# A change to a kernel

A Trainium2 kernel in raw Bass for eight cores. Each change is traced through the code before it is run; then its result is given, and at the end why.

## The inputs

From the reference program:

~~~python
kernel_name = 'mk_seq_postln_d1_jaxref_1024_cbb286'
def setup_inputs(seed: int = 0):
    np.random.seed(seed)
    _w = jnp.asarray
    def _L0_attn_setup():
        import jax, jax.numpy as jnp
        import numpy as np
        D_IN, W_POS = (1024, 128)
        POS2_, POS3_, SCR4_ = (144, 272, 403)
        B, S = (4, 4096)
        def _make_params():
            w_q = np.zeros((W_POS + 1, D_IN), dtype=np.float32)
            b_q = -np.ones(W_POS + 1, dtype=np.float32)
            for k in range(W_POS):
                w_q[k, POS3_ + k] = 2.0
            b_q[W_POS] = 1.0
            w_k = np.zeros((W_POS + 1, D_IN), dtype=np.float32)
            b_k = -np.ones(W_POS + 1, dtype=np.float32)
            for k in range(W_POS):
                w_k[k, POS2_ + k] = 2.0
            b_k[W_POS] = 0.0
            w_v = np.zeros((D_IN, D_IN), dtype=np.float32)
            b_v = np.zeros(D_IN, dtype=np.float32)
            b_v[SCR4_] = 1.0
            k_0 = np.zeros(W_POS + 1, dtype=np.float32)
            k_0[W_POS] = float(W_POS - 1)
            v_0 = np.zeros(D_IN, dtype=np.float32)
            return {k: jnp.asarray(v) for k, v in dict(w_q=w_q, b_q=b_q, w_k=w_k, b_k=b_k, w_v=w_v, b_v=b_v, k_0=k_0, v_0=v_0).items()}
        key = jax.random.key(seed)
        inp = {'x': jax.random.normal(key, (B, S, D_IN), dtype=jnp.float32)}
        inp.update(_make_params())
        return inp
    _L0_attn_in = _L0_attn_setup()
    def _L0_ffn_setup():
        import jax, jax.numpy as jnp
        import numpy as np
        ALPHA = 1.0
        key = jax.random.key(seed)
        ks = jax.random.split(key, 7)
        B, S, IN, OUT = (8, 8192, 1024, 1024)
        RANK, DDIM, UDIM = (4, 100, 50)
        return {'hidden_states': jax.random.normal(ks[0], (B, S, IN), dtype=jnp.float32), 'W': jax.random.normal(ks[1], (OUT, IN), dtype=jnp.float32) * 0.02, 'b': jax.random.normal(ks[2], (OUT,), dtype=jnp.float32) * 0.02, 'lora_down': jax.random.normal(ks[3], (RANK, DDIM), dtype=jnp.float32) * 0.1, 'lora_up': jax.random.normal(ks[4], (UDIM, RANK), dtype=jnp.float32) * 0.1, 'down_aux': jax.random.normal(ks[5], (DDIM, IN), dtype=jnp.float32) * 0.03, 'up_aux': jax.random.normal(ks[6], (OUT, UDIM), dtype=jnp.float32) * 0.03}
    _L0_ffn_in = _L0_ffn_setup()
    _d = {
        "L0_attn_x": _L0_attn_in["x"],
        "L0_attn_w_q": _L0_attn_in["w_q"],
        "L0_attn_b_q": _L0_attn_in["b_q"],
        "L0_attn_w_k": _L0_attn_in["w_k"],
        "L0_attn_b_k": _L0_attn_in["b_k"],
        "L0_attn_w_v": _L0_attn_in["w_v"],
        "L0_attn_b_v": _L0_attn_in["b_v"],
        "L0_attn_k_0": _L0_attn_in["k_0"],
        "L0_attn_v_0": _L0_attn_in["v_0"],
        "L0_ffn_W": _L0_ffn_in["W"],
        "L0_ffn_b": _L0_ffn_in["b"],
        "L0_ffn_lora_down": _L0_ffn_in["lora_down"],
        "L0_ffn_lora_up": _L0_ffn_in["lora_up"],
        "L0_ffn_down_aux": _L0_ffn_in["down_aux"],
        "L0_ffn_up_aux": _L0_ffn_in["up_aux"],
    }
    _x0 = _d["L0_attn_x"]
    _d["L0_attn_x"] = jax.random.normal(jax.random.fold_in(jax.random.key(seed), 1), (8, 2048, 1024), dtype=_x0.dtype)
    del _x0
    return _d
~~~

## The kernel

This version passes the check below. Parts that the changes do not touch are left out, as marked.

~~~python
import numpy as np
import concourse.bass as bass
import concourse.mybir as mybir
from concourse.bass_utils import run_bass_kernel_spmd
F32 = mybir.dt.float32
BF16 = mybir.dt.bfloat16
AX = mybir.AxisListType.X
OP = mybir.AluOpType
AF = mybir.ActivationFunctionType
S = 2048
D = 1024
NT = 16
ND = 8
EPS = 1e-5
WQ = 288
NS = 8
NWARM = 18
NFILL = 4
VU = ([(t, 0) for t in range(8)] + [(t, 1) for t in range(8)]
      + [(t, n) for t in range(8, NT) for n in range(2)])
VBANK = [u % 8 for u in range(16)] + [4 + u % 4 for u in range(16)]
VPREV = [max([p for p in range(u) if VBANK[p] == VBANK[u]], default=-1) for u in range(32)]
def build_nc():
    nc = bass.Bass("TRN2", target_bir_lowering=False)
    x_d = nc.dram_tensor("x", [S, D], F32, kind="ExternalInput")
    xP_d = nc.dram_tensor("xP", [16, 128, 1024], F32, kind="ExternalInput")
    wqkP_d = nc.dram_tensor("wqkP", [2, 128, 4 * WQ], F32, kind="ExternalInput")
    bcols_d = nc.dram_tensor("bcols", [128, 3], F32, kind="ExternalInput")
    wvP_d = nc.dram_tensor("wvP", [8, 128, 1024], F32, kind="ExternalInput")
    bvb_d = nc.dram_tensor("bvb", [128, D], F32, kind="ExternalInput")
    k0m_d = nc.dram_tensor("k0m", [128, 32], F32, kind="ExternalInput")
    k0e_d = nc.dram_tensor("k0e", [128, 164], F32, kind="ExternalInput")
    v0b_d = nc.dram_tensor("v0b", [128, D], F32, kind="ExternalInput")
    bb_d = nc.dram_tensor("bb", [128, D], F32, kind="ExternalInput")
    WT_d = nc.dram_tensor("WT", [D, D], F32, kind="ExternalInput")
    da_d = nc.dram_tensor("da", [100, D], F32, kind="ExternalInput")
    uaT_d = nc.dram_tensor("uaT", [50, D], F32, kind="ExternalInput")
    ldT_d = nc.dram_tensor("ldT", [100, 32], F32, kind="ExternalInput")
    lu_d = nc.dram_tensor("lu", [50, 32], F32, kind="ExternalInput")
    out_d = nc.dram_tensor("out", [S, D], F32, kind="ExternalOutput")
    sink_d = nc.dram_tensor("sink", [4, 512], F32, kind="Internal")
    top = [16512]
    def at(name, cols, dt, off):
        return nc.alloc_sbuf_tensor_at(name, [128, cols], dt, offset=off)
    def region(nbytes):
        off = top[0]
        top[0] += (nbytes + 31) // 32 * 32
        return off
    XT = at("XT", ND * S, BF16, region(ND * S * 2))
    WV = at("WV", ND * D, BF16, region(ND * D * 2))
    WQK = at("WQK", ND * WQ, BF16, region(ND * WQ * 2))
    o_stg = region(49152)
    STG = [at(f"stg{i}", 1024, F32, o_stg + i * 4096) for i in range(12)]
    PT = [at(f"pt{i}", S, BF16, o_stg + i * 4096) for i in range(4)]
    RING = [at(f"ring{i}", D, F32, o_stg + 16384 + i * 4096) for i in range(NS)]
    VH = at("VH", NT * D, BF16, region(NT * D * 2))
    QT = at("QT", S, BF16, region(S * 2))
    KT = at("KT", S, BF16, region(S * 2))
    KB = at("KB", S, BF16, region(S * 2))
    KE = at("KE", 512, BF16, region(1024))
    P = [at(f"p{i}", S, BF16, region(S * 2)) for i in range(2)]
    o_we = region(ND * D * 2)
    WEFF = at("WEFF", ND * D, BF16, o_we)
    WQS = at("WQS", ND * WQ, F32, o_we)
# ... lines 65 to 67 left out
    DAB = at("DAB", D, BF16, o_x1t)
    UAB = at("UAB", D, BF16, o_x1t + D * 2)
    BVB = at("BVB", D, F32, region(D * 4))
    V0B = at("V0B", D, F32, region(D * 4))
    BB = at("BB", D, F32, region(D * 4))
    VT = at("VT", D, F32, region(D * 4))
    AB = at("AB", D, BF16, region(D * 2))
    UB = at("UB", 512, BF16, region(1024))
    LDB = at("LDB", 32, BF16, region(64))
    LUB = at("LUB", 32, BF16, region(64))
    SK = at("SK", 512, F32, region(2048))
    WZ = at("WZ", 512, BF16, region(1024))
    K0M = at("K0M", 32, BF16, region(64))
    K0E = at("K0E", 164, BF16, region(352))
    QC = at("QC", 16, F32, region(64))
    BCOL = at("BCOL", 3, F32, region(32))
    EPSC = at("EPSC", 1, F32, region(32))
    M2 = at("M2", 32, F32, region(128))
    NM = at("NM", 16, F32, region(64))
    PS = at("PS", 16, F32, region(64))
    LACC = at("LACC", 16, F32, region(64))
    LS = at("LS", 16, F32, region(64))
    RLH = at("RLH", 16, F32, region(64))
    ST = at("ST", 24, F32, region(96))
    SQ = at("SQ", D, BF16, region(D * 2))
    SY = at("SY", 32, F32, region(128))
    SZ = at("SZ", 32, F32, region(128))
# ... lines 95 to 106 left out
    PB = nc.alloc_psum_tensor("PB", [128, 4096], F32)
    def bank(b, n=1):
        return PB[:, b * 512:(b + n) * 512]
    sem = nc.alloc_semaphore
    q_wqk = [sem(f"q_wqk{i}") for i in range(2)]
    q_xp = [sem(f"q_xp{i}") for i in range(16)]
    q_wv = [sem(f"q_wv{i}") for i in range(8)]
    q_bcol, q_bvb, q_v0b, q_bb, q_k0, q_srow, q_sk = (
        sem(n) for n in ("q_bcol", "q_bvb", "q_v0b", "q_bb", "q_k0", "q_srow", "q_sk"))
    t_kb, t_qc, v_kb, v_qc = (sem(n) for n in ("t_kb", "t_qc", "v_kb", "v_qc"))
    a_sq1, a_sq2, v_sy, v_sz = (sem(n) for n in ("a_sq1", "a_sq2", "v_sy", "v_sz"))
    q_lora, q_w = sem("q_lora"), sem("q_w")
# ... lines 119 to 121 left out
    q_out = [sem(f"q_out{i}") for i in range(NS)]
    t_qk, t_e2, t_sink, t_v, t_s = (sem(n) for n in ("t_qk", "t_e2", "t_sink", "t_v", "t_s"))
    t_lora, t_ct, t_pv, t_ffn = (sem(n) for n in ("t_lora", "t_ct", "t_pv", "t_ffn"))
    v_init, v_xp, v_wv, v_v, v_nm = (
        sem(n) for n in ("v_init", "v_xp", "v_wv", "v_v", "v_nm"))
    v_rl, v_y, v_weff, v_z, v_ag2 = (
        sem(n) for n in ("v_rl", "v_y", "v_weff", "v_z", "v_ag2"))
    a_wqk, a_wv, a_xp, a_qk, a_e2, a_sk, a_exp, a_ps = (
        sem(n) for n in ("a_wqk", "a_wv", "a_xp", "a_qk", "a_e2", "a_sk", "a_exp", "a_ps"))
    a_lora, a_ln1, a_r1, a_n1, a_x1b, a_ln2, a_r2, a_n2, a_out = (
        sem(n) for n in ("a_lora", "a_ln1", "a_r1", "a_n1", "a_x1b", "a_ln2", "a_r2", "a_n2",
                         "a_out"))
    v_mn1, v_mn2, v_out = (sem(n) for n in ("v_mn1", "v_mn2", "v_out"))
    g_dv, g_xb, g_vt, g_xs, g_x1, g_yb = (sem(n) for n in ("g_dv", "g_xb", "g_vt", "g_xs", "g_x1", "g_yb"))
    with nc.Block() as blk:
        @blk.sync
        def _(sy):
            def load_x(k, slot):
                sy.dma_start(STG[slot][:, :], xP_d[k, :, :]).then_inc(q_xp[k], 16)
            def load_wv(k, slot):
                sy.dma_start(STG[slot][:, :], wvP_d[k, :, :]).then_inc(q_wv[k], 16)
# ... lines 143 to 169 left out
            def store(k):
                sy.wait_ge(a_out, k + 1)
                sy.dma_start(out_d[k * 128:(k + 1) * 128, :],
                             RING[k % NS][:, :]).then_inc(q_out[k % NS], 16)
# ... lines 174 to 199 left out
        def _(te):
            def warm(n):
                for _ in range(n):
                    te.matmul(bank(7), WZ[:, 0:128], WZ[:, :], start=True, stop=True)
            def qk(sc):
                bq, bk = (2, 3) if sc % 2 == 1 else (0, 1)
                if sc == 0:
                    te.wait_ge(a_wqk, 2)
                    te.wait_ge(v_v, 10)
                elif sc == 1:
                    te.wait_ge(v_v, 12)
                elif sc == 2:
                    te.wait_ge(a_qk, 2)
                else:
                    te.wait_ge(v_xp, 8)
                    te.wait_ge(a_qk, 4)
                for c in range(ND):
                    rhs = XT[:, c * S + sc * 512:c * S + (sc + 1) * 512]
                    iq = te.matmul(bank(bq), WQK[:, c * WQ:c * WQ + 128], rhs,
                                   start=(c == 0), stop=(c == ND - 1))
                    ik = te.matmul(bank(bk), WQK[:, c * WQ + 128:c * WQ + 256], rhs,
                                   start=(c == 0), stop=(c == ND - 1))
                iq.then_inc(t_qk, 1)
                ik.then_inc(t_qk, 1)
            def vmm(u, c):
                t, n = VU[u]
                return te.matmul(bank(VBANK[u]),
                                 XT[:, c * S + t * 128:c * S + (t + 1) * 128],
                                 WV[:, c * D + n * 512:c * D + (n + 1) * 512],
                                 start=(c == 0), stop=(c == ND - 1))
            def vblocks(us, p):
                if p < 3:
                    for c in (2 * p, 2 * p + 1):
                        for u in us:
                            vmm(u, c)
                else:
                    for u in us:
                        vmm(u, 6)
                        vmm(u, 7).then_inc(t_v, 1)
            def vfirst():
                for p in range(4):
                    te.wait_ge(a_xp, p + 1)
                    te.wait_ge(v_wv, p + 1)
                    vblocks(range(0, 4), p)
                    if p < 3:
                        warm(NFILL)
                for p in range(4):
                    te.wait_ge(v_xp, p + 1)
                    vblocks(range(4, 8), p)
                for p in range(4):
                    te.wait_ge(a_wv, p + 1)
                    if p == 0:
                        for c in (0, 1):
                            for u in range(8, 12):
                                if c == 0:
                                    te.wait_ge(v_v, u - 7)
                                vmm(u, c)
                        for c in (0, 1):
                            for u in range(12, 16):
                                if c == 0:
                                    te.wait_ge(v_v, u - 7)
                                vmm(u, c)
                    else:
                        vblocks(range(8, 16), p)
            def vunit(u):
                te.wait_ge(v_v, VPREV[u] + 1)
                for c in range(ND):
                    ins = vmm(u, c)
                ins.then_inc(t_v, 1)
            def e2():
                te.wait_ge(a_xp, 8)
                te.wait_ge(v_xp, 8)
                te.wait_ge(v_v, 13)
                for c in range(ND):
                    for n in range(4):
                        ins = te.matmul(PB[32 * n:32 * n + 32, 2048:2560],
                                        WQK[:, c * WQ + 256:c * WQ + 288],
                                        XT[:, c * S + n * 512:c * S + (n + 1) * 512],
                                        start=(c == 0), stop=(c == ND - 1),
                                        tile_position=(0, 32 * n))
                ins.then_inc(t_e2, 1)
            def k_spread():
                te.wait_ge(a_e2, 1)
                te.wait_ge(q_k0, 32)
                te.wait_ge(v_v, 16)
                for n in range(4):
                    ins = te.matmul(bank(4 + n), K0E[32 * n:32 * n + 2, 32:160],
                                    KE[32 * n:32 * n + 2, :], start=True, stop=True,
                                    tile_position=(32 * n, 0))
                ins.then_inc(t_kb, 1)
            def q_columns():
                te.wait_ge(a_qk, 6)
                for m in range(4):
                    ins = te.matmul(bank(0)[:, 4 * m:4 * m + 4], KE[:, m * 128:(m + 1) * 128],
                                    K0E[:, 160:164], start=True, stop=True)
                ins.then_inc(t_qc, 1)
            def sinks():
                te.wait_ge(v_qc, 1)
                te.wait_ge(a_qk, 8)
                for n in range(4):
                    te.matmul(PB[32 * n:32 * n + 32, 512:1024], K0M[:, :],
                              QT[:, n * 512:(n + 1) * 512], start=True, stop=False,
                              tile_position=(0, 32 * n))
                for n in range(4):
                    ins = te.matmul(PB[32 * n:32 * n + 32, 512:1024], K0E[32 * n:32 * n + 2, 0:32],
                                    KE[32 * n:32 * n + 2, :], start=False, stop=True,
                                    tile_position=(32 * n, 32 * n))
                ins.then_inc(t_sink, 1)
            def lora():
                te.wait_ge(a_sk, 1)
                te.wait_ge(q_lora, 64)
                for h in range(2):
                    for n in range(2):
                        te.matmul(PB[32 * n:32 * n + 32, h * 512:(h + 1) * 512], LDB[0:100, :],
                                  DAB[0:100, h * 512:(h + 1) * 512], start=True, stop=True,
                                  tile_position=(0, 32 * n))
                for n in range(2):
                    ins = te.matmul(PB[32 * n:32 * n + 32, 1024:1536], LUB[0:50, :],
                                    UAB[0:50, n * 512:(n + 1) * 512], start=True, stop=True,
                                    tile_position=(0, 32 * n))
                ins.then_inc(t_lora, 1)
            def scores(j):
                te.wait_ge(a_exp, j) if j >= 1 else te.wait_ge(v_weff, 4)
                for n in range(4):
                    ins = te.matmul(bank(n), QT[:, j * 128:(j + 1) * 128],
                                    KT[:, n * 512:(n + 1) * 512], start=True, stop=True)
                ins.then_inc(t_s, 1)
            def ct(c):
                if c == 0:
                    te.wait_ge(a_lora, 1)
                elif 2 <= c < 4:
                    te.wait_ge(v_weff, c - 1)
                elif c == 4:
                    te.wait_ge(v_v, 32)
                elif c > 4:
                    te.wait_ge(v_weff, c)
                b = 2 * (c % 2) if c < 4 else 6
                for n in range(2):
                    ins = te.matmul(bank(b + n), AB[32 * n:32 * n + 4, c * 128:(c + 1) * 128],
                                    UB[32 * n:32 * n + 4, :], start=True, stop=True,
                                    tile_position=(32 * n, 0))
                ins.then_inc(t_ct, 1)
            def pv(i, n):
                if n == 0:
                    te.wait_ge(q_pt[i % 2], 16 * (i // 2 + 1))
                te.wait_ge(v_y, 2 * (i - 1) + n + 1) if i >= 1 else te.wait_ge(v_v, 31 + n)
                for c in range(NT):
                    ins = te.matmul(bank(4 + n), PT[i % 4][:, c * 128:(c + 1) * 128],
                                    VH[:, c * D + n * 512:c * D + (n + 1) * 512],
                                    start=(c == 0), stop=(c == NT - 1))
                ins.then_inc(t_pv, 1)
            def ffn(i, n):
                if n == 0:
                    te.wait_ge(q_x1t[i % 2], 16 * (i // 2 + 1))
                if i == 0:
                    te.wait_ge(v_weff, ND)
                else:
                    te.wait_ge(v_z, 2 * (i - 1) + n + 1)
                for c in range(ND):
                    ins = te.matmul(bank(6 + n), X1T[i % 4][:, c * 128:(c + 1) * 128],
                                    WEFF[:, c * D + n * 512:c * D + (n + 1) * 512],
                                    start=(c == 0), stop=(c == ND - 1))
                ins.then_inc(t_ffn, 1)
            def ffn_end():
                i = NT - 1
                te.wait_ge(v_y, 2 * i + 1)
                for q, dst in ((2, bank(7)[:, 0:256]), (3, bank(4)[:, 0:256])):
                    if q == 2:
                        te.wait_ge(v_z, 2 * (i - 1) + 2)
                    for c in range(ND):
                        ins = te.matmul(dst, X1T[i % 4][:, c * 128:(c + 1) * 128],
                                        WEFF[:, c * D + q * 256:c * D + (q + 1) * 256],
                                        start=(c == 0), stop=(c == ND - 1))
                    ins.then_inc(t_ffn, 1)
            te.wait_ge(v_init, 1)
            warm(NWARM)
            vfirst()
            qk(0)
            qk(1)
            e2()
            qk(2)
            k_spread()
            qk(3)
            q_columns()
            te.wait_ge(v_kb, 1)
            vunit(16)
            sinks()
            for u in range(17, 21):
                vunit(u)
            lora()
            vunit(21)
            ct(0)
            ct(1)
            vunit(22)
            ct(2)
            vunit(23)
            ct(3)
            vunit(24)
            scores(0)
            for u in range(25, 29):
                vunit(u)
            scores(1)
            for u in range(29, 32):
                vunit(u)
            for i in range(NT):
                if i + 2 < NT:
                    scores(i + 2)
                pv(i, 0)
                if i < 2:
                    ct(4 + 2 * i)
                pv(i, 1)
                if i < 2:
                    ct(5 + 2 * i)
                elif i < NT - 2:
                    ffn(i - 2, 0)
                    ffn(i - 2, 1)
            for i in range(NT - 4, NT - 1):
# ... lines 417 to 421 left out
        def _(ve):
            ve.memset(WZ[:, :], 0.0).then_inc(v_init, 1)
            ve.memset(EPSC[:, :], EPS / 4).then_inc(v_init, 1)
            def cast_wv(k):
# ... lines 426 to 431 left out
            def cast_x(k, slot):
                sc, p = divmod(k, 4)
                ve.wait_ge(q_xp[k], 16)
                ve.tensor_copy(
                    XT[:, :].rearrange("p (c w) -> p c w",
                                       c=ND)[:, 2 * p:2 * p + 2, sc * 512:(sc + 1) * 512],
                    STG[slot][:, :].rearrange("p (c w) -> p c w", c=2)).then_inc(v_xp, 1)
            def vevac(u):
                t, n = VU[u]
                ve.wait_ge(t_v, u + 1)
                ve.tensor_copy(VH[:, t * D + n * 512:t * D + (n + 1) * 512],
                               bank(VBANK[u])).then_inc(v_v, 1)
            def smax(j):
                ve.wait_ge(t_s, j + 1)
                ve.scalar_tensor_tensor(bank(0, 4), KB[:, :], QC[:, j:j + 1], bank(0, 4),
                                        OP.mult, OP.add)
                ve.drain()
                ve.reduce_max(M2[:, 2 * j:2 * j + 1], bank(0, 4), axis=AX)
                ve.drain()
                if j == 0:
                    ve.wait_ge(q_sk, 16)
                ve.tensor_reduce(NM[:, j:j + 1], M2[:, 2 * j:2 * j + 2], axis=AX, op=OP.max,
                                 negate=True).then_inc(v_nm, 1)
            def row_sum(j):
                ve.wait_ge(a_ps, j + 1)
                ve.tensor_scalar(LS[:, j:j + 1], LACC[:, j:j + 1], PS[:, j:j + 1], 2.0,
                                 OP.add, OP.mult)
                ve.drain()
                ve.reciprocal(RLH[:, j:j + 1], LS[:, j:j + 1]).then_inc(v_rl, 1)
            def y_half(i, n):
                sl = slice(n * 512, (n + 1) * 512)
                ve.wait_ge(t_pv, 2 * i + n + 1)
                if n == 0:
                    ve.wait_ge(g_xs, i + 1)
                ve.scalar_tensor_tensor(RING[i % NS][:, sl], bank(4 + n), RLH[:, i:i + 1],
                                        RING[i % NS][:, sl], OP.mult, OP.add,
                                        accum_out=SY[:, 2 * i + n:2 * i + n + 1]
                                        ).then_inc(v_y, 1)
            def mean1(i):
                ve.wait_ge(v_y, 2 * i + 2)
                ve.tensor_scalar(MN1[:, i:i + 1], SY[:, 2 * i:2 * i + 1],
                                 SY[:, 2 * i + 1:2 * i + 2], -1.0 / D,
                                 OP.add, OP.mult).then_inc(v_mn1, 1)
            def weff(c):
                ve.wait_ge(t_ct, c + 1)
                if c == 0:
                    ve.wait_ge(q_w, 128)
                ve.tensor_tensor(WEFF[:, c * D:(c + 1) * D],
                                 bank(2 * (c % 2) if c < 4 else 6, 2),
                                 WEFF[:, c * D:(c + 1) * D], OP.add).then_inc(v_weff, 1)
            def z_half(i, n):
                sl = slice(n * 512, (n + 1) * 512)
                ve.wait_ge(t_ffn, 2 * i + n + 1)
                if n == 0:
                    ve.wait_ge(g_yb, i + 1)
                ve.scalar_tensor_tensor(RING[i % NS][:, sl], bank(6 + n), 1.0,
                                        RING[i % NS][:, sl], OP.mult, OP.add,
                                        accum_out=SZ[:, 2 * i + n:2 * i + n + 1]
                                        ).then_inc(v_z, 1)
            def mean2(i):
                ve.wait_ge(v_z, 2 * i + 2)
                ve.tensor_scalar(MN2[:, i:i + 1], SZ[:, 2 * i:2 * i + 1],
                                 SZ[:, 2 * i + 1:2 * i + 2], -1.0 / D,
                                 OP.add, OP.mult).then_inc(v_mn2, 1)
            def z_end():
# ... lines 497 to 512 left out
                ve.tensor_scalar(RING[i % NS][:, 512:1024], RING[i % NS][:, 512:1024],
                                 MV2[:, 0:1], R2[:, i:i + 1],
                                 OP.subtract, OP.mult).then_inc(v_out, 1)
            for p in range(4):
                cast_wv(p)
# ... lines 518 to 521 left out
                vevac(u)
            for p in range(4):
                cast_x(12 + p, 8 + p)
            ve.wait_ge(t_kb, 1)
            ve.tensor_copy(KB[:, :], bank(4, 4)).then_inc(v_kb, 1)
            ve.wait_ge(t_qc, 1)
            ve.tensor_copy(QC[:, :].rearrange("p (n m) -> p m n", n=4),
                           bank(0)[:, 0:16].rearrange("p (m n) -> p m n", m=4)).then_inc(v_qc, 1)
            for u in range(16, 22):
                vevac(u)
            weff(0)
            weff(1)
            vevac(22)
            weff(2)
            vevac(23)
            weff(3)
            vevac(24)
            ve.wait_ge(v_qc, 1)
            smax(0)
            vevac(25)
            vevac(26)
            row_sum(0)
            vevac(27)
            vevac(28)
            smax(1)
            for u in range(29, 32):
                vevac(u)
            row_sum(1)
            for i in range(NT):
                if i + 2 < NT:
                    smax(i + 2)
                y_half(i, 0)
                if i < 2:
                    weff(4 + 2 * i)
                y_half(i, 1)
                mean1(i)
                if i + 2 < NT:
                    row_sum(i + 2)
                if i < 2:
                    weff(5 + 2 * i)
                elif i < NT - 2:
                    z_half(i - 2, 0)
                    z_half(i - 2, 1)
                    mean2(i - 2)
# ... lines 566 to 571 left out
        def _(ac):
            ac.preload_act_table_set("natural_log_exp_and_others")
            def cast_wqk(h):
                ac.wait_ge(q_wqk[h], 16)
                ac.activation(WQK[:, 4 * h * WQ:4 * (h + 1) * WQ],
                              WQS[:, 4 * h * WQ:4 * (h + 1) * WQ], AF.Copy).then_inc(a_wqk, 1)
# ... lines 578 to 584 left out
            def cast_x(k, slot):
                sc, p = divmod(k, 4)
                ac.wait_ge(q_xp[k], 16)
                ac.activation(
                    XT[:, :].rearrange("p (c w) -> p c w",
                                       c=ND)[:, 2 * p:2 * p + 2, sc * 512:(sc + 1) * 512],
                    STG[slot][:, :].rearrange("p (c w) -> p c w", c=2),
                    AF.Copy).then_inc(a_xp, 1)
            def qk_evac(sc):
                bq, bk = (2, 3) if sc % 2 == 1 else (0, 1)
                if sc == 0:
                    ac.wait_ge(q_bcol, 16)
                ac.wait_ge(t_qk, 2 * sc + 2)
                ac.activation(QT[:, sc * 512:(sc + 1) * 512], bank(bq), AF.Identity,
                              bias=BCOL[:, 0:1], scale=1.0).then_inc(a_qk, 1)
                ac.activation(KT[:, sc * 512:(sc + 1) * 512], bank(bk), AF.Identity,
                              bias=BCOL[:, 1:2], scale=1.0).then_inc(a_qk, 1)
            def pexp(j):
                ac.wait_ge(v_nm, j + 1)
                if j >= 2:
                    ac.wait_ge(q_pt[j % 2], 16 * (j // 2))
                ac.activation(P[j % 2][:, :], bank(0, 4), AF.Exp, bias=NM[:, j:j + 1], scale=1.0,
                              accum_out=LACC[:, j:j + 1]).then_inc(a_exp, 1)
                ac.activation(PS[:, j:j + 1], M2[:, 2 * j + 1:2 * j + 2], AF.Exp,
                              bias=NM[:, j:j + 1], scale=1.0).then_inc(a_ps, 1)
            def rstd1(i):
                ac.wait_ge(v_mn1, i + 1)
# ... lines 612 to 625 left out
            def x1b(i):
                ac.wait_ge(a_n1, i + 1)
                ac.activation(X1B[i % 2][:, :], RING[i % NS][:, :], AF.Identity,
                              bias=NM1[:, i:i + 1], scale=R1[:, i:i + 1]).then_inc(a_x1b, 1)
# ... lines 630 to 649 left out
            def norm2(i):
                ac.wait_ge(a_n2, i + 1)
                w = D if i < NT - 1 else 512
                ac.activation(RING[i % NS][:, 0:w], RING[i % NS][:, 0:w], AF.Identity,
                              bias=NM2[:, i:i + 1], scale=R2[:, i:i + 1]).then_inc(a_out, 1)
# ... lines 655 to 662 left out
            for sc in range(2):
                qk_evac(sc)
            ac.wait_ge(t_e2, 1)
            ac.activation(KE[:, :], bank(4), AF.Identity,
                          bias=BCOL[:, 2:3], scale=1.0).then_inc(a_e2, 1)
            for sc in range(2, 4):
                qk_evac(sc)
            ac.wait_ge(t_sink, 1)
            ac.activation(SK[:, :], bank(1), AF.Copy).then_inc(a_sk, 1)
            ac.wait_ge(a_sk, 1)
            ac.dma_start(sink_d[:, :], SK[0:128:32, :]).then_inc(q_srow, 16)
            ac.wait_ge(t_lora, 1)
            ac.activation(AB[0:64, :], PB[0:64, 0:1024], AF.Copy)
            ac.activation(UB[0:64, :], PB[0:64, 1024:1536], AF.Copy).then_inc(a_lora, 1)
            ac.wait_ge(q_srow, 16)
            ac.dma_start(M2[:, :].rearrange("p (j k) -> p j k", k=2)[:, :, 1],
                         sink_d.rearrange("n (j p) -> p (n j)", p=128),
                         allow_slow_non_contiguous=True).then_inc(q_sk, 16)
            pexp(0)
            pexp(1)
            ac.wait_ge(v_init, 2)
            for i in range(NT):
                if 3 <= i < NT - 1:
                    rstd2(i - 3)
# ... lines 687 to 698 left out
        def _(g):
            g.wait_ge(a_wqk, 2)
            g.wait_ge(v_xp, 8)
            g.wait_ge(a_xp, 8)
            g.dma_start(K0M[:, :], k0m_d[:, :]).then_inc(q_k0, 16)
            g.dma_start(K0E[:, :], k0e_d[:, :]).then_inc(q_k0, 16)
            g.dma_start(DAB[0:100, :], da_d[:, :]).then_inc(q_lora, 16)
            g.dma_start(UAB[0:50, :], uaT_d[:, :]).then_inc(q_lora, 16)
            g.dma_start(LDB[0:100, :], ldT_d[:, :]).then_inc(q_lora, 16)
            g.dma_start(LUB[0:50, :], lu_d[:, :]).then_inc(q_lora, 16)
            for c in range(ND):
                g.dma_start(WEFF[:, c * D:(c + 1) * D],
                            WT_d[c * 128:(c + 1) * 128, :]).then_inc(q_w, 16)
            g.wait_ge(q_sk, 16)
            for i in range(NS):
                g.dma_start(RING[i][:, :], x_d[i * 128:(i + 1) * 128, :]).then_inc(q_x[i], 16)
            def add_bv(i):
                g.wait_ge(q_x[i], 16)
                g.tensor_tensor(RING[i % NS][:, :], RING[i % NS][:, :], BVB[:, :],
                                OP.add).then_inc(g_xb, 1)
            def add_sink(i):
                add_bv(i)
# ... lines 721 to 751 left out
_NC_CACHE = {}
def pieces(a, blocks):
    v = a.reshape(blocks, 512, 4, 2, 128).transpose(0, 2, 4, 3, 1)
    return np.ascontiguousarray(v.reshape(blocks * 4, 128, 1024))
def kernel(**inp):
# ... lines 757 to 763 left out
    k0 = np.asarray(inp["L0_attn_k_0"], dtype=np.float32)
    v0 = np.asarray(inp["L0_attn_v_0"], dtype=np.float32)
    W = np.asarray(inp["L0_ffn_W"], dtype=np.float32)
# ... lines 767 to 773 left out
    wqkT[:, 128:256] = wk[:128].T
    wqkT[:, 256] = wk[128]
    wqkT[:, 257] = wq[128]
    bcols = np.zeros((128, 3), dtype=np.float32)
    bcols[:, 0] = bq[:128]
    bcols[:, 1] = bk[:128]
    bcols[0::32, 2] = bk[128]
    bcols[1::32, 2] = bq[128]
    k0m = np.zeros((128, 32), dtype=np.float32)
    k0m[:, 0] = k0[:128]
    k0e = np.zeros((128, 164), dtype=np.float32)
    k0e[1::32, 0] = k0[128]
    k0e[0::32, 32:160] = 1.0
    for n in range(4):
        k0e[32 * n + 1, 160 + n] = 1.0
    ldT = np.zeros((100, 32), dtype=np.float32)
    ldT[:, 0:4] = ld.T
    luT = np.zeros((50, 32), dtype=np.float32)
    luT[:, 0:4] = lu
    common = dict(
        wqkP=np.ascontiguousarray(
            wqkT.reshape(2, 4, 128, WQ).transpose(0, 2, 1, 3).reshape(2, 128, 4 * WQ)),
        bcols=bcols,
        wvP=pieces(wv, 2),
        bvb=np.ascontiguousarray(np.tile(bv[None, :], (128, 1))),
        k0m=k0m,
        k0e=k0e,
        v0b=np.ascontiguousarray(np.tile(v0[None, :], (128, 1))),
        bb=np.ascontiguousarray(np.tile(b[None, :], (128, 1))),
        WT=np.ascontiguousarray(W.T),
# ... lines 804 to 812 left out
    for core in range(8):
# ... lines 814 to 821 left out
~~~

## The check

Each version is built for the chip and then run in the instruction-level simulator with its race detector on. The run must end, and the outputs must be finite and agree with the reference within bounds. A version can fail by a data race, a semaphore race, a deadlock, NaN or inf, wrong values, a read of memory that it has not written, or a refusal by the build. The simulator fills memory that was never written with NaN and refuses most reads of bytes that still belong to an earlier tile.

## Change 1, to the kernel above

~~~diff
--- before.py
+++ after.py
@@ -18,18 +18,20 @@
 NFILL = 4
 VU = ([(t, 0) for t in range(8)] + [(t, 1) for t in range(8)]
       + [(t, n) for t in range(8, NT) for n in range(2)])
-VBANK = [u % 8 for u in range(16)] + [4 + u % 4 for u in range(16)]
+VBANK = [u % 8 for u in range(16)] + [4] + [4 + u % 4 for u in range(15)]
+VACT = (18, 19, 22, 23, 24, 25, 26, 27, 30, 31)
+VDONE = [sum((w in VACT) == (u in VACT) for w in range(u + 1)) for u in range(32)]
 VPREV = [max([p for p in range(u) if VBANK[p] == VBANK[u]], default=-1) for u in range(32)]
 def build_nc():
     nc = bass.Bass("TRN2", target_bir_lowering=False)
     x_d = nc.dram_tensor("x", [S, D], F32, kind="ExternalInput")
     xP_d = nc.dram_tensor("xP", [16, 128, 1024], F32, kind="ExternalInput")
     wqkP_d = nc.dram_tensor("wqkP", [2, 128, 4 * WQ], F32, kind="ExternalInput")
-    bcols_d = nc.dram_tensor("bcols", [128, 3], F32, kind="ExternalInput")
+    bcols_d = nc.dram_tensor("bcols", [128, 4], F32, kind="ExternalInput")
     wvP_d = nc.dram_tensor("wvP", [8, 128, 1024], F32, kind="ExternalInput")
     bvb_d = nc.dram_tensor("bvb", [128, D], F32, kind="ExternalInput")
-    k0m_d = nc.dram_tensor("k0m", [128, 32], F32, kind="ExternalInput")
-    k0e_d = nc.dram_tensor("k0e", [128, 164], F32, kind="ExternalInput")
+    k0m_d = nc.dram_tensor("k0m", [128, 2], F32, kind="ExternalInput")
+    pick_d = nc.dram_tensor("pick", [128, 132], F32, kind="ExternalInput")
     v0b_d = nc.dram_tensor("v0b", [128, D], F32, kind="ExternalInput")
     bb_d = nc.dram_tensor("bb", [128, D], F32, kind="ExternalInput")
     WT_d = nc.dram_tensor("WT", [D, D], F32, kind="ExternalInput")
@@ -38,7 +40,6 @@
     ldT_d = nc.dram_tensor("ldT", [100, 32], F32, kind="ExternalInput")
     lu_d = nc.dram_tensor("lu", [50, 32], F32, kind="ExternalInput")
     out_d = nc.dram_tensor("out", [S, D], F32, kind="ExternalOutput")
-    sink_d = nc.dram_tensor("sink", [4, 512], F32, kind="Internal")
     top = [16512]
     def at(name, cols, dt, off):
         return nc.alloc_sbuf_tensor_at(name, [128, cols], dt, offset=off)
@@ -75,12 +76,11 @@
     UB = at("UB", 512, BF16, region(1024))
     LDB = at("LDB", 32, BF16, region(64))
     LUB = at("LUB", 32, BF16, region(64))
-    SK = at("SK", 512, F32, region(2048))
     WZ = at("WZ", 512, BF16, region(1024))
-    K0M = at("K0M", 32, BF16, region(64))
-    K0E = at("K0E", 164, BF16, region(352))
+    K0M = at("K0M", 2, BF16, region(32))
+    PICK = at("PICK", 132, BF16, region(288))
     QC = at("QC", 16, F32, region(64))
-    BCOL = at("BCOL", 3, F32, region(32))
+    BCOL = at("BCOL", 4, F32, region(32))
     EPSC = at("EPSC", 1, F32, region(32))
     M2 = at("M2", 32, F32, region(128))
     NM = at("NM", 16, F32, region(64))
@@ -111,8 +111,8 @@
     q_wqk = [sem(f"q_wqk{i}") for i in range(2)]
     q_xp = [sem(f"q_xp{i}") for i in range(16)]
     q_wv = [sem(f"q_wv{i}") for i in range(8)]
-    q_bcol, q_bvb, q_v0b, q_bb, q_k0, q_srow, q_sk = (
-        sem(n) for n in ("q_bcol", "q_bvb", "q_v0b", "q_bb", "q_k0", "q_srow", "q_sk"))
+    q_bcol, q_bvb, q_v0b, q_bb, q_k0 = (
+        sem(n) for n in ("q_bcol", "q_bvb", "q_v0b", "q_bb", "q_k0"))
     t_kb, t_qc, v_kb, v_qc = (sem(n) for n in ("t_kb", "t_qc", "v_kb", "v_qc"))
     a_sq1, a_sq2, v_sy, v_sz = (sem(n) for n in ("a_sq1", "a_sq2", "v_sy", "v_sz"))
     q_lora, q_w = sem("q_lora"), sem("q_w")
@@ -122,12 +122,12 @@
     q_out = [sem(f"q_out{i}") for i in range(NS)]
     t_qk, t_e2, t_sink, t_v, t_s = (sem(n) for n in ("t_qk", "t_e2", "t_sink", "t_v", "t_s"))
     t_lora, t_ct, t_pv, t_ffn = (sem(n) for n in ("t_lora", "t_ct", "t_pv", "t_ffn"))
-    v_init, v_xp, v_wv, v_v, v_nm = (
-        sem(n) for n in ("v_init", "v_xp", "v_wv", "v_v", "v_nm"))
+    v_init, v_xp, v_wv, v_v, v_nm, v_sk, a_v = (
+        sem(n) for n in ("v_init", "v_xp", "v_wv", "v_v", "v_nm", "v_sk", "a_v"))
     v_rl, v_y, v_weff, v_z, v_ag2 = (
         sem(n) for n in ("v_rl", "v_y", "v_weff", "v_z", "v_ag2"))
-    a_wqk, a_wv, a_xp, a_qk, a_e2, a_sk, a_exp, a_ps = (
-        sem(n) for n in ("a_wqk", "a_wv", "a_xp", "a_qk", "a_e2", "a_sk", "a_exp", "a_ps"))
+    a_wqk, a_wv, a_xp, a_qk, a_e2, a_exp, a_ps = (
+        sem(n) for n in ("a_wqk", "a_wv", "a_xp", "a_qk", "a_e2", "a_exp", "a_ps"))
     a_lora, a_ln1, a_r1, a_n1, a_x1b, a_ln2, a_r2, a_n2, a_out = (
         sem(n) for n in ("a_lora", "a_ln1", "a_r1", "a_n1", "a_x1b", "a_ln2", "a_r2", "a_n2",
                          "a_out"))
@@ -261,18 +261,20 @@
                                 vmm(u, c)
                     else:
                         vblocks(range(8, 16), p)
+            def v_moved(u):
+                te.wait_ge(a_v if u in VACT else v_v, VDONE[u])
             def vunit(u):
-                te.wait_ge(v_v, VPREV[u] + 1)
+                v_moved(VPREV[u])
                 for c in range(ND):
                     ins = vmm(u, c)
                 ins.then_inc(t_v, 1)
             def e2():
                 te.wait_ge(a_xp, 8)
                 te.wait_ge(v_xp, 8)
-                te.wait_ge(v_v, 13)
+                te.wait_ge(v_v, 14)
                 for c in range(ND):
                     for n in range(4):
-                        ins = te.matmul(PB[32 * n:32 * n + 32, 2048:2560],
+                        ins = te.matmul(PB[32 * n:32 * n + 32, 2560:3072],
                                         WQK[:, c * WQ + 256:c * WQ + 288],
                                         XT[:, c * S + n * 512:c * S + (n + 1) * 512],
                                         start=(c == 0), stop=(c == ND - 1),
@@ -281,9 +283,9 @@
             def k_spread():
                 te.wait_ge(a_e2, 1)
                 te.wait_ge(q_k0, 32)
-                te.wait_ge(v_v, 16)
+                te.wait_ge(v_v, 17)
                 for n in range(4):
-                    ins = te.matmul(bank(4 + n), K0E[32 * n:32 * n + 2, 32:160],
+                    ins = te.matmul(bank(4 + n), PICK[32 * n:32 * n + 2, 4:132],
                                     KE[32 * n:32 * n + 2, :], start=True, stop=True,
                                     tile_position=(32 * n, 0))
                 ins.then_inc(t_kb, 1)
@@ -291,58 +293,68 @@
                 te.wait_ge(a_qk, 6)
                 for m in range(4):
                     ins = te.matmul(bank(0)[:, 4 * m:4 * m + 4], KE[:, m * 128:(m + 1) * 128],
-                                    K0E[:, 160:164], start=True, stop=True)
+                                    PICK[:, 0:4], start=True, stop=True)
                 ins.then_inc(t_qc, 1)
             def sinks():
-                te.wait_ge(v_qc, 1)
+                te.wait_ge(a_lora, 1)
                 te.wait_ge(a_qk, 8)
-                for n in range(4):
-                    te.matmul(PB[32 * n:32 * n + 32, 512:1024], K0M[:, :],
-                              QT[:, n * 512:(n + 1) * 512], start=True, stop=False,
-                              tile_position=(0, 32 * n))
-                for n in range(4):
-                    ins = te.matmul(PB[32 * n:32 * n + 32, 512:1024], K0E[32 * n:32 * n + 2, 0:32],
-                                    KE[32 * n:32 * n + 2, :], start=False, stop=True,
-                                    tile_position=(32 * n, 32 * n))
+                for j in range(NT):
+                    ins = te.matmul(bank(7)[:, j:j + 1], QT[:, j * 128:(j + 1) * 128],
+                                    K0M[:, 0:1], start=True, stop=True)
                 ins.then_inc(t_sink, 1)
             def lora():
-                te.wait_ge(a_sk, 1)
+                te.wait_ge(v_kb, 1)
                 te.wait_ge(q_lora, 64)
                 for h in range(2):
-                    for n in range(2):
-                        te.matmul(PB[32 * n:32 * n + 32, h * 512:(h + 1) * 512], LDB[0:100, :],
-                                  DAB[0:100, h * 512:(h + 1) * 512], start=True, stop=True,
-                                  tile_position=(0, 32 * n))
-                for n in range(2):
-                    ins = te.matmul(PB[32 * n:32 * n + 32, 1024:1536], LUB[0:50, :],
-                                    UAB[0:50, n * 512:(n + 1) * 512], start=True, stop=True,
-                                    tile_position=(0, 32 * n))
+                    for n in range(4):
+                        te.matmul(PB[32 * n:32 * n + 32, 2560 + h * 512:3072 + h * 512],
+                                  LDB[0:100, :], DAB[0:100, h * 512:(h + 1) * 512],
+                                  start=True, stop=True, tile_position=(0, 32 * n))
+                for n in range(4):
+                    ins = te.matmul(PB[32 * n:32 * n + 32, 3584:4096], LUB[0:50, :],
+                                    UAB[0:50, (n % 2) * 512:(n % 2 + 1) * 512],
+                                    start=True, stop=True, tile_position=(0, 32 * n))
                 ins.then_inc(t_lora, 1)
             def scores(j):
-                te.wait_ge(a_exp, j) if j >= 1 else te.wait_ge(v_weff, 4)
+                if j == 0:
+                    te.wait_ge(v_qc, 1)
+                else:
+                    te.wait_ge(a_exp, j)
+                if j in (1, 2):
+                    te.wait_ge(v_weff, 2 + 2 * j)
                 for n in range(4):
                     ins = te.matmul(bank(n), QT[:, j * 128:(j + 1) * 128],
                                     KT[:, n * 512:(n + 1) * 512], start=True, stop=True)
                 ins.then_inc(t_s, 1)
+            def ct_pair(p):
+                te.wait_ge(a_exp, 2 if p == 2 else 1)
+                if p == 1:
+                    te.wait_ge(v_weff, 2)
+                for g in range(4):
+                    c = 2 * p + g // 2
+                    ins = te.matmul(bank(g), AB[32 * g:32 * g + 4, c * 128:(c + 1) * 128],
+                                    UB[32 * g:32 * g + 4, :], start=True, stop=True,
+                                    tile_position=(32 * g, 0))
+                ins.then_inc(t_ct, 1)
             def ct(c):
-                if c == 0:
-                    te.wait_ge(a_lora, 1)
-                elif 2 <= c < 4:
-                    te.wait_ge(v_weff, c - 1)
-                elif c == 4:
-                    te.wait_ge(v_v, 32)
-                elif c > 4:
-                    te.wait_ge(v_weff, c)
-                b = 2 * (c % 2) if c < 4 else 6
+                if c == 6:
+                    v_moved(31)
+                    v_moved(28)
+                else:
+                    te.wait_ge(v_weff, 7)
                 for n in range(2):
-                    ins = te.matmul(bank(b + n), AB[32 * n:32 * n + 4, c * 128:(c + 1) * 128],
+                    ins = te.matmul(bank(6 + n), AB[32 * n:32 * n + 4, c * 128:(c + 1) * 128],
                                     UB[32 * n:32 * n + 4, :], start=True, stop=True,
                                     tile_position=(32 * n, 0))
                 ins.then_inc(t_ct, 1)
             def pv(i, n):
                 if n == 0:
                     te.wait_ge(q_pt[i % 2], 16 * (i // 2 + 1))
-                te.wait_ge(v_y, 2 * (i - 1) + n + 1) if i >= 1 else te.wait_ge(v_v, 31 + n)
+                if i >= 1:
+                    te.wait_ge(v_y, 2 * (i - 1) + n + 1)
+                else:
+                    v_moved(29)
+                    v_moved(31)
                 for c in range(NT):
                     ins = te.matmul(bank(4 + n), PT[i % 4][:, c * 128:(c + 1) * 128],
                                     VH[:, c * D + n * 512:c * D + (n + 1) * 512],
@@ -376,41 +388,39 @@
             vfirst()
             qk(0)
             qk(1)
+            te.wait_ge(a_xp, 8)
+            vunit(16)
             e2()
             qk(2)
             k_spread()
             qk(3)
             q_columns()
-            te.wait_ge(v_kb, 1)
-            vunit(16)
+            lora()
+            vunit(17)
             sinks()
-            for u in range(17, 21):
+            scores(0)
+            for u in range(18, 22):
                 vunit(u)
-            lora()
-            vunit(21)
-            ct(0)
-            ct(1)
+            ct_pair(0)
             vunit(22)
-            ct(2)
             vunit(23)
-            ct(3)
+            ct_pair(1)
             vunit(24)
-            scores(0)
-            for u in range(25, 29):
+            vunit(25)
+            scores(1)
+            for u in range(26, 30):
                 vunit(u)
-            scores(1)
-            for u in range(29, 32):
-                vunit(u)
+            ct_pair(2)
+            vunit(30)
+            vunit(31)
             for i in range(NT):
                 if i + 2 < NT:
                     scores(i + 2)
                 pv(i, 0)
                 if i < 2:
-                    ct(4 + 2 * i)
+                    ct(6 + i)
                 pv(i, 1)
-                if i < 2:
-                    ct(5 + 2 * i)
-                elif i < NT - 2:
+                if 2 <= i < NT - 2:
                     ffn(i - 2, 0)
                     ffn(i - 2, 1)
             for i in range(NT - 4, NT - 1):
@@ -449,7 +459,7 @@
                 ve.reduce_max(M2[:, 2 * j:2 * j + 1], bank(0, 4), axis=AX)
                 ve.drain()
                 if j == 0:
-                    ve.wait_ge(q_sk, 16)
+                    ve.wait_ge(v_sk, 1)
                 ve.tensor_reduce(NM[:, j:j + 1], M2[:, 2 * j:2 * j + 2], axis=AX, op=OP.max,
                                  negate=True).then_inc(v_nm, 1)
             def row_sum(j):
@@ -473,11 +483,11 @@
                                  SY[:, 2 * i + 1:2 * i + 2], -1.0 / D,
                                  OP.add, OP.mult).then_inc(v_mn1, 1)
             def weff(c):
-                ve.wait_ge(t_ct, c + 1)
+                ve.wait_ge(t_ct, c // 2 + 1 if c < 6 else c - 2)
                 if c == 0:
                     ve.wait_ge(q_w, 128)
                 ve.tensor_tensor(WEFF[:, c * D:(c + 1) * D],
-                                 bank(2 * (c % 2) if c < 4 else 6, 2),
+                                 bank(2 * (c % 2) if c < 6 else 6, 2),
                                  WEFF[:, c * D:(c + 1) * D], OP.add).then_inc(v_weff, 1)
             def z_half(i, n):
                 sl = slice(n * 512, (n + 1) * 512)
@@ -522,44 +532,42 @@
                 vevac(u)
             for p in range(4):
                 cast_x(12 + p, 8 + p)
+            vevac(16)
             ve.wait_ge(t_kb, 1)
             ve.tensor_copy(KB[:, :], bank(4, 4)).then_inc(v_kb, 1)
             ve.wait_ge(t_qc, 1)
             ve.tensor_copy(QC[:, :].rearrange("p (n m) -> p m n", n=4),
                            bank(0)[:, 0:16].rearrange("p (m n) -> p m n", m=4)).then_inc(v_qc, 1)
-            for u in range(16, 22):
-                vevac(u)
-            weff(0)
-            weff(1)
-            vevac(22)
-            weff(2)
-            vevac(23)
-            weff(3)
-            vevac(24)
+            vevac(17)
             ve.wait_ge(v_qc, 1)
+            ve.wait_ge(t_sink, 1)
+            ve.wait_ge(q_bcol, 16)
+            ve.scalar_tensor_tensor(M2[:, :].rearrange("p (j k) -> p j k", k=2)[:, :, 1],
+                                    QC[:, :], BCOL[:, 3:4], bank(7)[:, 0:16],
+                                    OP.mult, OP.add).then_inc(v_sk, 1)
             smax(0)
-            vevac(25)
-            vevac(26)
+            vevac(20)
+            vevac(21)
             row_sum(0)
-            vevac(27)
+            for c in range(4):
+                weff(c)
+            smax(1)
             vevac(28)
-            smax(1)
-            for u in range(29, 32):
-                vevac(u)
+            vevac(29)
             row_sum(1)
+            weff(4)
+            weff(5)
             for i in range(NT):
                 if i + 2 < NT:
                     smax(i + 2)
                 y_half(i, 0)
                 if i < 2:
-                    weff(4 + 2 * i)
+                    weff(6 + i)
                 y_half(i, 1)
                 mean1(i)
                 if i + 2 < NT:
                     row_sum(i + 2)
-                if i < 2:
-                    weff(5 + 2 * i)
-                elif i < NT - 2:
+                if 2 <= i < NT - 2:
                     z_half(i - 2, 0)
                     z_half(i - 2, 1)
                     mean2(i - 2)
@@ -599,6 +607,11 @@
                               bias=BCOL[:, 0:1], scale=1.0).then_inc(a_qk, 1)
                 ac.activation(KT[:, sc * 512:(sc + 1) * 512], bank(bk), AF.Identity,
                               bias=BCOL[:, 1:2], scale=1.0).then_inc(a_qk, 1)
+            def vmove(u):
+                t, n = VU[u]
+                ac.wait_ge(t_v, u + 1)
+                ac.activation(VH[:, t * D + n * 512:t * D + (n + 1) * 512], bank(VBANK[u]),
+                              AF.Copy).then_inc(a_v, 1)
             def pexp(j):
                 ac.wait_ge(v_nm, j + 1)
                 if j >= 2:
@@ -663,23 +676,21 @@
             for sc in range(2):
                 qk_evac(sc)
             ac.wait_ge(t_e2, 1)
-            ac.activation(KE[:, :], bank(4), AF.Identity,
+            ac.activation(KE[:, :], bank(5), AF.Identity,
                           bias=BCOL[:, 2:3], scale=1.0).then_inc(a_e2, 1)
             for sc in range(2, 4):
                 qk_evac(sc)
-            ac.wait_ge(t_sink, 1)
-            ac.activation(SK[:, :], bank(1), AF.Copy).then_inc(a_sk, 1)
-            ac.wait_ge(a_sk, 1)
-            ac.dma_start(sink_d[:, :], SK[0:128:32, :]).then_inc(q_srow, 16)
             ac.wait_ge(t_lora, 1)
-            ac.activation(AB[0:64, :], PB[0:64, 0:1024], AF.Copy)
-            ac.activation(UB[0:64, :], PB[0:64, 1024:1536], AF.Copy).then_inc(a_lora, 1)
-            ac.wait_ge(q_srow, 16)
-            ac.dma_start(M2[:, :].rearrange("p (j k) -> p j k", k=2)[:, :, 1],
-                         sink_d.rearrange("n (j p) -> p (n j)", p=128),
-                         allow_slow_non_contiguous=True).then_inc(q_sk, 16)
+            ac.activation(AB[:, :], PB[:, 2560:3584], AF.Copy)
+            ac.activation(UB[:, :], PB[:, 3584:4096], AF.Copy).then_inc(a_lora, 1)
+            vmove(18)
+            vmove(19)
             pexp(0)
+            for u in range(22, 28):
+                vmove(u)
             pexp(1)
+            vmove(30)
+            vmove(31)
             ac.wait_ge(v_init, 2)
             for i in range(NT):
                 if 3 <= i < NT - 1:
@@ -701,7 +712,7 @@
             g.wait_ge(v_xp, 8)
             g.wait_ge(a_xp, 8)
             g.dma_start(K0M[:, :], k0m_d[:, :]).then_inc(q_k0, 16)
-            g.dma_start(K0E[:, :], k0e_d[:, :]).then_inc(q_k0, 16)
+            g.dma_start(PICK[:, :], pick_d[:, :]).then_inc(q_k0, 16)
             g.dma_start(DAB[0:100, :], da_d[:, :]).then_inc(q_lora, 16)
             g.dma_start(UAB[0:50, :], uaT_d[:, :]).then_inc(q_lora, 16)
             g.dma_start(LDB[0:100, :], ldT_d[:, :]).then_inc(q_lora, 16)
@@ -709,7 +720,6 @@
             for c in range(ND):
                 g.dma_start(WEFF[:, c * D:(c + 1) * D],
                             WT_d[c * 128:(c + 1) * 128, :]).then_inc(q_w, 16)
-            g.wait_ge(q_sk, 16)
             for i in range(NS):
                 g.dma_start(RING[i][:, :], x_d[i * 128:(i + 1) * 128, :]).then_inc(q_x[i], 16)
             def add_bv(i):
@@ -774,18 +784,18 @@
     wqkT[:, 128:256] = wk[:128].T
     wqkT[:, 256] = wk[128]
     wqkT[:, 257] = wq[128]
-    bcols = np.zeros((128, 3), dtype=np.float32)
+    bcols = np.zeros((128, 4), dtype=np.float32)
     bcols[:, 0] = bq[:128]
     bcols[:, 1] = bk[:128]
     bcols[0::32, 2] = bk[128]
     bcols[1::32, 2] = bq[128]
-    k0m = np.zeros((128, 32), dtype=np.float32)
+    bcols[:, 3] = k0[128]
+    k0m = np.zeros((128, 2), dtype=np.float32)
     k0m[:, 0] = k0[:128]
-    k0e = np.zeros((128, 164), dtype=np.float32)
-    k0e[1::32, 0] = k0[128]
-    k0e[0::32, 32:160] = 1.0
+    pick = np.zeros((128, 132), dtype=np.float32)
     for n in range(4):
-        k0e[32 * n + 1, 160 + n] = 1.0
+        pick[32 * n + 1, n] = 1.0
+    pick[0::32, 4:132] = 1.0
     ldT = np.zeros((100, 32), dtype=np.float32)
     ldT[:, 0:4] = ld.T
     luT = np.zeros((50, 32), dtype=np.float32)
@@ -797,7 +807,7 @@
         wvP=pieces(wv, 2),
         bvb=np.ascontiguousarray(np.tile(bv[None, :], (128, 1))),
         k0m=k0m,
-        k0e=k0e,
+        pick=pick,
         v0b=np.ascontiguousarray(np.tile(v0[None, :], (128, 1))),
         bb=np.ascontiguousarray(np.tile(b[None, :], (128, 1))),
         WT=np.ascontiguousarray(W.T),
~~~

### Trace

1. The diff in order.
- `VBANK`, `VACT`, `VDONE`: remap V units 16 to 31 over banks 4 to 7 and split their evacuation between `v_v` (Vector) and `a_v` (Scalar).
- Inputs: `bcols` becomes four columns, `k0m` two; `pick` replaces `k0e`; `sink_d`, `SK` and `K0E` go.
- Semaphores: `q_srow`, `q_sk`, `a_sk` go; `v_sk`, `a_v` arrive.
- Tensor queue: `vunit` waits by `v_moved`; `e2` moves to bank 5; `k_spread` and `q_columns` read `PICK`; `sinks` writes bank 7 columns 0 to 15; `lora` writes banks 5 to 7; `ct_pair` uses banks 0 to 3; new waits in `scores`, `ct`, `pv`; the order changes.
- Vector queue: `smax(0)` waits on `v_sk`; `weff` indices; `vevac(16)` is earlier; a new M2 instruction; a new order.
- Scalar queue: `vmove`; KE from bank 5; AB and UB from banks 5 to 7; sink DMAs removed.
- GpSimd: loads PICK; `g.wait_ge(q_sk, 16)` removed. Host: builds the arrays.

2. Unit table. `VBANK` for 16 to 31 is 4, then 4,5,6,7,4,5,6,7,4,5,6,7,4,5,6. So `VPREV` is 16→12, 17→16, 18→13, 19→14, 20→15, 21→17, 22→18, 28→24, 31→27. `VDONE`: 16→17, 17→18, 20→19, 21→20, 28→21, 29→22 on `v_v`; 18→1, 19→2, 22→3, 27→8, 30→9, 31→10 on `a_v`. Vector evacuates 16, 17, 20, 21, 28, 29 and Scalar 18, 19, 22 to 27, 30, 31, in those orders, so the counts name the right units.

3. Does `e2` in bank 5 meet unit 13? `te.wait_ge(v_v, 14)` covers unit 13's read. Unit 16 uses bank 4 behind `v_v` 13 and reads XT tile 8 behind `a_xp` 8. KE comes from `bank(5)` after `t_e2`. `k_spread` takes banks 4 to 7 with `v_v` 17 and `a_e2` 1, which covers units 12 to 16 and the KE read. No overlap there.

4. New operands. `q_k0` reaches 32 through the K0M and PICK loads. `k_spread` waits for it before either is read on the Tensor queue. PICK rows 32n+1, columns 0 to 3, select the q row; rows 32n, columns 4 to 131, are ones and rows 32n+1 there are zeros, so K is broadcast as before. QC column 4n+m is still filled from bank 0 column 4m+n. BCOL column 3 holds `k0[128]`; the new instruction has one PSUM tensor input, `bank(7)[:, 0:16]`, which the Trainium skill's PSUM page allows. The BCOL load itself is in left-out lines.

5. `lora`: `v_kb` 1 frees banks 4 to 7. It writes banks 5, 6 (AB) and 7 (UB) in four column strips. Strip g of UB holds half g%2, so `ct_pair(p)` puts tile c=2p+g//2, half g%2, into bank g, and `weff(c)` reads banks 2(c%2) and the next. Right values, and each row tile has its own bank.

6. `sinks`: `a_lora` 1 frees bank 7 from UB's read and `a_qk` 8 completes QT. Sixteen matmuls write `bank(7)[:, j:j+1]`, then `t_sink` 1. Each start clears bits, not data, so earlier columns survive. Vector reads with `bank(7)[:, 0:16]` after `t_sink` and signals `.then_inc(v_sk, 1)`.

7. Which instruction next writes bank 7? Tensor order is `sinks()`, `scores(0)`, then `for u in range(18, 22): vunit(u)`. Unit 20 has bank 4+(20-17)%4 = 7. Its guard is `v_moved(VPREV[20])` = `v_moved(15)`, which is `v_v` ≥ 16. `VPREV` knows only V units, not the sinks in between. `k_spread` had already required `v_v` 17, so this wait is satisfied long before.

8. Could another wait order the M2 read ahead of unit 20? After `sinks` the Tensor queue waits: `scores(0)` on `v_qc` 1, which Vector increments before the M2 instruction; `vunit(18)` on `v_v` 14; `vunit(19)` on `v_v` 15; `vunit(20)` on `v_v` 16. The M2 instruction follows `vevac(17)`, whose count is 18. None of these thresholds lies behind it. `v_sk` has one waiter, `ve.wait_ge(v_sk, 1)` in `smax(0)`, on Vector itself. The first Tensor wait that implies the read is `ct_pair(0)` with `a_exp` 1, or the later `v_v` 19 before unit 24; both come after unit 20 is issued.

9. Consequence. Vector's read of bank 7 columns 0 to 15, on all partitions, and unit 20's matmul write of the whole bank are on different engines with no path between them. Usually 20 matmuls (four scores, sixteen for units 18 and 19) give Vector time, yet Vector may be held by `q_bcol` or anything earlier. The skill's PSUM page says to guard PSUM by bank and quadrant with semaphores, and that a simultaneous TensorE write and VectorE read collides. Elapsed time is not an ordering, so this is an unordered write after read.

10. Remaining unit banks. Unit 17 reuses bank 4 after `v_v` 17 and `v_kb`; units 18 and 19 reuse banks 5 and 6 after the AB read, by `a_lora` in `sinks`. Unit 21 waits for `v_v` 18; 22 for `a_v` 1; 28 for `a_v` 5; 31 for `a_v` 8. `pv(0)` waits for `v_v` 22 and `a_v` 10, so all of VH is in place.

11. Cycles? Scalar runs 18, 19, `pexp(0)`, 22 to 27, `pexp(1)`, 30, 31. `pexp(0)` needs `smax(0)`, which needs `scores(0)`, issued before. `ct_pair(0)` needs `a_exp` 1; `scores(1)` needs `v_weff` 4, after `ct_pair(1)`; `ct_pair(2)` needs `a_exp` 2, after unit 27; `scores(2)` needs `v_weff` 6. `ct(6)` gives `t_ct` 4 and `weff(6)` waits for 4; `ct(7)` gives 5. No cycle in the printed lines.

12. Removed `q_sk` wait: RING overlays STG slots 4 to 11. GpSimd still waits for `v_xp` 8 and `a_xp` 8. The last Vector x casts follow the printed `vevac(u)` loop; if that covers units 0 to 15 (its range is left out), `t_v` 16 implies `a_wv` 4, so the weight casts are over too. RING is then free.

13. Weighing. Steps 7 to 9 give one fault, on printed lines: bank 7 is rewritten by unit 20 with no wait on the M2 read. It needs no unusual values, and a race detector that follows semaphores would find it whatever the timing. Values in the likely schedule would be right, and nothing points to a hang. The forecast is a data race.

Verdict before the run: it fails with a data race (chance of passing: 6 in 100).

### Result

The version failed with a data race.

~~~text
PsumBankConflict: PSUM bank conflict (core 0): PE WRITE(PB) and the earlier DVE READ(PB) both use PSUM bank 7, partitions 0-31, and nothing orders them: the earlier instruction is DVE instruction #35 and engine PE is only synchronized with DVE instructions through #33.
Prior Instruction I-1841 : DVE TensorScalarPtr out=[dt.float32@M2_101_set+1:[[32, 128], [2, 16]]] in=[dt.float32@QC_98_set:[[16, 128], [1, 16]], dt.float32@BCOL_99_set+3:[[4, 128], [1, 1]], dt.float32@PB_set+3584:[[4096, 128], [1, 16]]] op0=AluOpType.mult reverse0=False op1=AluOpType.add reverse1=False apply_transpose=False is_tensor_scalar_addr=False is_scalar_tensor_tensor=True is_tensor_tensor_scan=False negate_second_output=False  update:S[v_sk]++1
Current Instruction I-688 :  PE Matmult out=[dt.float32@PB_set+3584:[[4096, 128], [1, 512]]] in=[dt.bfloat16@WV_44_set:[[8192, 128], [1, 512]], dt.bfloat16@XT_43_set+1280:[[16384, 128], [1, 128]]] start_tensor_calc=True stop_tensor_calc=False tile_size=(128, 128) tile_position=(0, 0) 
~~~

## Trying a fix

Steps 7 to 9 found this: I-1841 is Vector's M2 instruction (DVE #35, updating `v_sk`), I-688 the opening matmul of unit 20 in PSUM bank 7. PE is ordered only through DVE #33. Unit 20 must wait for `v_sk` 1.

~~~diff
--- before.py
+++ after.py
@@ -266,4 +266,6 @@
             def vunit(u):
                 v_moved(VPREV[u])
+                if u == 20:
+                    te.wait_ge(v_sk, 1)
                 for c in range(ND):
                     ins = vmm(u, c)
~~~

`v_sk` rises when the M2 instruction completes, so unit 20 can no longer overwrite bank 7 under its read. That instruction needs unit 17, `q_columns`, `sinks` and the BCOL load, none behind unit 20, so no cycle arises. Units 17 to 19 already have `v_kb` or `a_lora` ahead of them. The remaining risk is a hidden second fault, above all in RING's earlier loads after the removed `q_sk` wait, which rest partly on left-out lines. Chance of passing: 85 in 100.

The patched version passed the check.

The pass confirms that waiting for `v_sk` 1 orders bank 7's M2 read before unit 20; the patched version was not run on a chip. It cures the fault with the one edge needed. The printed lines show no other bank to mend: units 17 to 19 are covered as the forecast says. Its doubt about RING rests partly on left-out lines, and the pass shows no fault there.

## Why change 1 failed

The deciding rule is that two engines on one PSUM bank need an ordering between them. It is in the message, and the Trainium skill's PSUM page says the same of bank and quadrant.

In the starting kernel the sinks used columns 512 to 1024 (bank 1), and `lora` waited for `a_sk` before rewriting it; the change removed that wait together with the SK copy.

On a chip nothing orders the pair either: overlap collides by that page, and a late read would take V sums for sink scores (not run).

The trace in hindsight. Steps 7 and 8 decided it, and both hold: the guard of unit 20 asks for a count that had already been required, and no other Tensor wait before that unit implies the M2 read. In step 9, that the 20 matmuls "usually" give Vector time is a guess. That step is wrong that `q_bcol` may hold Vector there: `t_sink` 1 comes after `a_qk` 8, and Scalar waits for `q_bcol` 16 before its first increment of `a_qk`, so the BCOL load has landed by then. The missing ordering does not depend on this. Step 4's BCOL load and step 12's `vevac(u)` range rest on left-out lines, as those steps say. The patched version's pass is consistent with steps 10 to 12 finding no second fault under this check.

To carry over. When a new result is put in a PSUM bank that a rotation of units also uses, find the next unit on that bank and check that its wait covers the new reader, since a table such as `VPREV` counts only the units.
